# A change to a kernel

A Trainium2 kernel in raw Bass. Each change is traced through the code before it is run; then its result is given, and at the end why.

## The inputs

From the reference program:

~~~python
kernel_name = 'mk_cond_resid_d4_seqx_r8_0f8b9c'
~~~

The reference program's inputs, by name, type and shape:

~~~text
x: float32 [8, 128, 512]
itok_B_0_23: int32 [8]
itok_B_0_15: int32 [8]
itok_B_3_7: int32 [8]
itok_Bx16_0_63: int32 [8, 16]
itok_B_207_1644: int32 [8]
L0_cond_W: float32 [512, 512]
L0_cond_b: float32 [512]
L0_cond_lora_As: float32 [32, 512, 16]
L0_cond_lora_Bs: float32 [32, 16, 512]
L1_cond_weight: float32 [16, 512, 512]
L2_cond_A: float32 [8, 512, 16]
L2_cond_B: float32 [8, 16, 512]
L3_cond_Wq: float32 [4096, 512]
L3_cond_Wk: float32 [1024, 512]
L3_cond_Wv: float32 [1024, 512]
L3_cond_Wo: float32 [512, 4096]
L3_cond_q_norm_w: float32 [128]
L3_cond_k_norm_w: float32 [128]
L3_cond_k_cache: float32 [64, 32, 8, 128]
L3_cond_v_cache: float32 [64, 32, 8, 128]
~~~

## The kernel

This version passes the check below. Parts that the changes do not touch are left out, as marked.

~~~python
from contextlib import ExitStack
import numpy as np
import concourse.bass as bass
from concourse import mybir
ALU = mybir.AluOpType
ACT = mybir.ActivationFunctionType
F32 = mybir.dt.float32
F32R = mybir.dt.float32r
I32 = mybir.dt.int32
P = 128
B = 8
HID = 512
# ... lines 13 to 25 left out
UNITS = HK * B
# ... lines 27 to 30 left out
BLOCK = 32
NB = P // BLOCK
# ... lines 33 to 43 left out
def build(nc, x, x_t, ids0, ids1, ids2, table, lens, w0_t, bias0, lora_a, lora_b, w1_t, w2_b, w2_a,
          w_qkvo, q_norm, k_norm, k_rows, v_rows, inv_freq, row_in_table, ident_in, out):
    ctx = ExitStack()
    with ctx:
# ... lines 48 to 71 left out
        blocks_dram = nc.dram_tensor("blocks_placed", [2 * NB, BLOCK, NB, CH * 2 * BLOCK], F32).ap()
# ... lines 73 to 163 left out
        with ExitStack() as p2:
# ... lines 165 to 181 left out
            blocks = sb("blocks", [P, 2, NB, CH, 2, BLOCK], scope=p2)
            prob_t = sb("prob_t", [P, NB * CH * GROUP * BLOCK], scope=p2)
# ... lines 184 to 208 left out
            blocks_out, pt_in = psem("blocks_out"), psem("pt_in")
            pv_done, ot_hi_out, ot_lo_out = psem("pv_done"), psem("ot_hi_out"), psem("ot_lo_out")
            out_proj, y_added, out_in = psem("out_proj"), psem("y_added"), psem("out_in")
            last_turned, last_kept_act, last_kept_dve = psem("last_turned"), psem("last_kept_act"), psem("last_kept_dve")
# ... lines 213 to 217 left out
            def turned_probs(c, pair):
                return prob_t[:, :].rearrange("p (t a c h q) -> p t h a c q", t=2, a=NB, c=CH, h=2)[:, pair, :, :, c, :]
            def send_blocks(issuer, pair):
                issuer.dma_start(blocks_dram[pair * NB:(pair + 1) * NB, :, :, :].rearrange("a i j r -> (a i) (j r)"),
                                 blocks[:, pair, :, :, :, :].rearrange("p j c h q -> p (j c h q)")).then_inc(blocks_out, 16)
            def place_rows(issuer, j):
                issuer.dma_start(prob_t[j * BLOCK:(j + 1) * BLOCK, :].rearrange("p (a r) -> p a r", a=2 * NB),
                                 blocks_dram[:, :, j, :].rearrange("a i r -> i a r")).then_inc(pt_in, 16)
# ... lines 226 to 234 left out
            with nc.Block() as block:
                @block.sync
                def _(sp):
# ... lines 238 to 242 left out
                        if not first:
                            sp.dma_start(xbt[:, at, :], one(x_t, e)).then_inc(xt_in[at], 16)
                        id0 = sp.value_load(ids[0:1, 0, bass.ds(e, 1)], min_val=0, max_val=SLOTS0 - 1)
                        sp.dma_start(a0[:, at, :, :], one(lora_a, id0)).then_inc(ab0_in[at], 16)
                        if not first:
                            sp.wait_ge(b0_lo_out, e - 1)
                            sp.nop(nofuse=True)
                        for row in (HIGH, LOW, AGAIN):
                            sp.dma_start(b0[row:row + RANK, at, :], one(lora_b, id0)).then_inc(ab0_in[at], 16)
                        if not first:
                            sp.wait_ge(x1_out, e - 1)
                            sp.nop(nofuse=True)
                        sp.dma_start(xb[:, at, :], one(x, e)).then_inc(x_in[at], 16)
                    def second_weights(i, s, first=False):
                        e, at = 2 * i + s, slot(s)
                        if not first:
                            sp.wait_ge(l1_done, e - 1)
                            sp.nop(nofuse=True)
                        id1 = sp.value_load(ids[0:1, 1, bass.ds(e, 1)], min_val=0, max_val=SLOTS1 - 1)
                        sp.dma_start(w1[:, at, :, :], one(w1_t, id1)).then_inc(w1_in[at], 16)
                    def third_adapter(i, s, first=False):
                        e, at = 2 * i + s, slot(s)
                        if not first:
                            sp.wait_ge(l2_done, e - 1)
                            sp.nop(nofuse=True)
                        id2 = sp.value_load(ids[0:1, 2, bass.ds(e, 1)], min_val=0, max_val=SLOTS2 - 1)
                        sp.dma_start(b2[:, at, :, :], one(w2_b, id2)).then_inc(ab2_in[at], 16)
                        for row in (HIGH, LOW, AGAIN):
                            sp.dma_start(a2[row:row + RANK, at, :], one(w2_a, id2)).then_inc(ab2_in[at], 16)
                    sp.dma_start(xbt[:, 0, :], one(x_t, 0)).then_inc(xt_in[0], 16)
                    for k in range(KT):
                        sp.dma_start(w0_raw[:, k, :], w0_t[:, k, :]).then_inc(w0_in[k], 16)
                    sp.dma_start(xbt[:, 1, :], one(x_t, 1)).then_inc(xt_in[1], 16)
                    sp.wait_ge(stacks_set, 1)
                    for at in (0, 1):
                        for row in (HIGH, LOW, AGAIN):
                            sp.dma_start(b0[row + RANK:row + RANK + 1, at, :], bias0).then_inc(bias_in, 16)
                    sp.wait_ge(ids_in, 16)
                    first_input(0, 0, first=True)
                    sp.dma_start(ids[:, 1, :], ids1).then_inc(other_ids_in, 16)
                    sp.dma_start(ids[:, 2, :], ids2).then_inc(other_ids_in, 16)
                    sp.dma_start(ident[:, :], ident_in).then_inc(ident_in_place, 16)
                    sp.wait_ge(other_ids_in, 32)
                    second_weights(0, 0, first=True)
                    first_input(0, 1, first=True)
                    def layers(i, s, input_next=True, weights_next=True, first=False, start=False):
                        if input_next:
                            first_input(i, s + 2)
                        if weights_next:
                            second_weights(i, s + 1, first=start)
                        third_adapter(i, s, first=first)
                    layers(0, 0, first=True, start=True)
                    layers(0, 1, first=True)
                    with sp.Fori(1, B // 2 - 1) as i:
                        layers(i, 0)
                        layers(i, 1)
                    sp.wait_ge(xt_stored, 16)
                    sp.dma_start(x_s[:, :, :].bitcast(F32), xt_dram[0:1, :, :, :].rearrange("a p s c -> p (a s) c")).then_inc(x_s_in, 16)
                    layers(B // 2 - 1, 0, input_next=False)
                    layers(B // 2 - 1, 1, input_next=False, weights_next=False)
                    def next_input(u):
                        sp.wait_ge(kv_proj, u)
                        sp.nop(nofuse=True)
                        sp.dma_start(x_s[:, :, :].bitcast(F32), xt_dram[bass.ds(u & 7, 1), :, :, :].rearrange("a p s c -> p (a s) c")).then_inc(x_s_in, 16)
                    def next_weights(n):
                        sp.wait_ge(w_split, n + AHEAD)
                        sp.nop(nofuse=True)
                        sp.dma_start(w_raw[:, 0, :], w_qkvo[bass.ds(n + AHEAD, 1), :, :].rearrange("a p c -> p (a c)")).then_inc(w_raw_in, 16)
                    def place_blocks(n, first=False):
                        sp.wait_ge(blocks_turned, GROUP * n + 2)
                        sp.nop(nofuse=True)
                        if not first:
                            sp.wait_ge(pt_in, 16 * NB * n)
                            sp.nop(nofuse=True)
                        send_blocks(sp, 0)
                        sp.wait_ge(blocks_turned, GROUP * (n + 1))
                        sp.nop(nofuse=True)
                        send_blocks(sp, 1)
                        sp.wait_ge(blocks_out, 32 * (n + 1))
                        sp.nop(nofuse=True)
# ... lines 323 to 329 stand in the diff
                        sp.nop(nofuse=True)
                        sp.dma_start(out[bass.ds(u & 7, 1), :, :].rearrange("a p c -> p (a c)"),
                                     y[:, bass.ds(u & 7, 1), :].rearrange("p a c -> p (a c)")).then_inc(out_in, 16)
                    def step(n, inputs, weights, finished, placed=True, first=False):
                        if inputs:
                            next_input(n + 2)
                        if weights:
                            next_weights(n + 1)
                        if placed:
                            place_blocks(n, first)
                        if finished:
                            store_out(n - 2)
                    sp.wait_ge(xt_stored, 32)
                    next_input(1)
                    next_weights(0)
                    sp.wait_ge(xt_stored, 16 * B)
                    step(0, True, True, False, first=True)
                    with sp.Fori(1, UNITS - AHEAD - 1) as n:
                        step(n, True, True, False)
                    with sp.Fori(UNITS - AHEAD - 1, UNITS - B + 2) as n:
                        step(n, True, False, False)
                    with sp.Fori(UNITS - B + 2, UNITS - 2) as n:
                        step(n, True, False, True)
                    step(UNITS - 2, False, False, True)
                    step(UNITS - 1, False, False, True, placed=False)
                    store_out(UNITS - 2)
                    store_out(UNITS - 1)
                    sp.wait_ge(out_in, 16 * B)
                @block.gpsimd
                def _(pool):
                    steps = [0]
                    def step(ins):
                        steps[0] += 1
                        ins.then_inc(pool_step, 1)
                        pool.wait_ge(pool_step, steps[0])
                    nc.gpsimd.iota(pos[:, :], [[1, CCH], [CCH, P]], base=0, channel_multiplier=0,
                                   allow_small_or_imprecise_dtypes=True)
                    nc.gpsimd.memset(neg_half[:, :], -0.5)
                    pool.dma_start(len_i[:, :], lens.partition_broadcast(P)).then_inc(tables_in, 16)
                    pool.dma_start(freq[:, :], inv_freq.partition_broadcast(P)).then_inc(tables_in, 16)
                    pool.dma_start(tab_i[:, :], table).then_inc(tables_in, 16)
                    pool.dma_start(part_row[:, :], row_in_table).then_inc(tables_in, 16)
                    pool.dma_start(wq_row[:, :], q_norm.partition_broadcast(P)).then_inc(tables_in, 16)
                    pool.dma_start(wk_row[:, :], k_norm.partition_broadcast(P)).then_inc(tables_in, 16)
                    step(nc.gpsimd.iota(row_f[:, :], [[0, B]], base=0, channel_multiplier=1,
                                        allow_small_or_imprecise_dtypes=True))
                    pool.wait_ge(tables_in, 16 * 6)
                    step(nc.gpsimd.tensor_copy(len_f[:, :], len_i[:, :]))
                    step(nc.gpsimd.tensor_tensor(row_f[:, :], row_f[:, :], len_f[:, :], ALU.add))
                    step(nc.gpsimd.tensor_tensor(
                        ang, row_f[:, :].rearrange("p (b d) -> p b d", d=1).broadcast_to([P, B, D // 2]),
                        freq[:, :].rearrange("p (b d) -> p b d", b=1).broadcast_to([P, B, D // 2]), ALU.mult))
                    for quarter, arg in ((0, sin_arg), (1, cos_arg)):
                        step(nc.gpsimd.tensor_scalar(whole_turns, ang, 1.0 / TWO_PI, 0.25 * quarter, ALU.mult, ALU.add))
                        step(nc.gpsimd.tensor_scalar(whole_turns, whole_turns, ROUND_MAGIC, ROUND_MAGIC, ALU.add, ALU.subtract))
                        left = ang
                        for part in (TURN_A, TURN_B, TURN_C):
                            step(nc.gpsimd.tensor_scalar(taken, whole_turns, part, None, ALU.mult))
                            step(nc.gpsimd.tensor_tensor(arg, left, taken, ALU.subtract))
                            left = arg
                        step(nc.gpsimd.tensor_scalar(arg, arg, 0.5 * np.pi * quarter, PI_BELOW, ALU.add, ALU.min))
                        step(nc.gpsimd.tensor_scalar(arg, arg, -PI_BELOW, None, ALU.max))
                    nc.gpsimd.tensor_copy(wq_signed[:, 0:D // 2], wq_row[:, 0:D // 2])
                    nc.gpsimd.tensor_scalar(wq_signed[:, D // 2:], wq_row[:, D // 2:], -1.0, None, ALU.mult)
                    nc.gpsimd.tensor_copy(wk_signed[:, 0:D // 2], wk_row[:, 0:D // 2])
                    nc.gpsimd.tensor_scalar(wk_signed[:, D // 2:], wk_row[:, D // 2:], -1.0, None, ALU.mult).then_inc(arg_set, 1)
                    pool.wait_ge(row_id_set, 1)
                    for row, row_set, raw, rows, arrived in ((k_row, k_row_set, k_raw, k_rows, k_in), (v_row, v_row_set, v_raw, v_rows, v_in)):
                        nc.gpsimd.tensor_copy(row[:, :], row_id[:, 0:1]).then_inc(row_set, 1)
                        pool.wait_ge(row_set, 1)
                        nc.gpsimd.indirect_dma_start(
                            raw[:, :], None, rows, bass.IndirectOffsetOnAxis(row[:, 0:1], axis=0)).then_inc(arrived, 16)
                    def load_chunk(j, at):
                        pool.dma_start(w_raw[:, at, :], one(w_qkvo, 2 * j + at)).then_inc(w_first_in[at], 16)
                    def split_chunk(j, at):
                        c = 2 * j + at
                        pool.wait_ge(w_first_in[at], 16 * (j + 1))
                        pool.nop(nofuse=True)
                        weight_high(nc.gpsimd.tensor_copy, c, w_raw[:, at, :]).then_inc(w_rounded, 1)
                        pool.wait_ge(w_rounded, c + 1)
# ... lines 410 to 434 left out
                    def next_values(u):
                        pool.wait_ge(pv_done, 2 * u)
# ... lines 437 to 445 left out
                    def move_new_value(u, values):
                        pool.wait_ge(vn_out, u + 1)
                        if values:
                            pool.wait_ge(pv_done, 2 * u)
# ... lines 450 to 458 left out
                    def last_values(u):
                        pool.wait_ge(pv_done, 2 * (u - 1))
# ... lines 461 to 494 left out
                def _(act):
# ... lines 496 to 550 left out
                        t = 2 * i + s
                        if t2:
                            second_turned(t - 1, first=second)
                        first_turned(t, first=first)
                        if t3:
                            third_turned(t - 2, first=third)
                        if t2:
                            last_factor_high(i, s - 1, first=second)
                        if h0_next:
                            first_factor_high(i, s + 1)
                        if t2:
                            second_low_rank(t - 1, first=second)
                        if h0_next:
                            lora_high(t + 1, beside=t if t2 else None)
                        if input_next:
                            input_high(i, s + 2)
                        if t3:
                            store(t - 2)
                    input_high(0, 0, first=True)
                    for k in range(KT):
                        act.wait_ge(w0_in[k], 16)
                        copy(w0_hi[:, k, :], w0_raw[:, k, :]).then_inc(w0_hi_out, 1)
                    first_factor_high(0, 0, first=True)
                    lora_high(0, first=True)
                    input_high(0, 1)
                    layers(0, 0, t2=False, t3=False, first=True)
                    layers(0, 1, t3=False, second=True)
                    layers(1, 0, third=True)
                    layers(1, 1)
                    layers(2, 0)
                    act.wait_ge(arg_set, 1)
                    nc.scalar.activation(sin_t[:, :, :], sin_arg, ACT.Sin)
                    nc.scalar.activation(cos_t[:, :, :], cos_arg, ACT.Sin).then_inc(trig_done, 1)
                    layers(2, 1)
                    layers(B // 2 - 1, 0, input_next=False)
                    second_turned(B - 2)
                    first_turned(B - 1)
                    third_turned(B - 3)
                    last_factor_high(B // 2 - 1, 0)
                    store(B - 3)
                    nc.scalar.activation(exp_warm[:, :], ident[:, 0:1], ACT.Exp)
                    def copy(dst, src):
                        return nc.scalar.activation(dst, src, ACT.Copy)
                    def square(src, h):
                        nc.scalar.activation(junk[:, h, :], src, ACT.Square, accum_out=sq[:, h:h + 1]).then_inc(sq_done, 1)
                    def query_squares(u, heads, first=False):
                        act.wait_ge(q_rotated, u + 1)
                        if not first:
                            act.wait_ge(var_done, u)
                        for h in heads:
                            square(ps_q[:, h * D:(h + 1) * D], h)
                    def key_squares(u):
                        act.wait_ge(kv_proj, u + 1)
                        square(ps_kv[:, 0:D], GROUP)
                    def scale_key(u):
                        act.wait_ge(key_summed, u + 1)
                        act.wait_ge(rstd_done, u + 1)
                        nc.scalar.activation(rot[:, GROUP, :], key_sum[:, :], ACT.Copy, scale=rstd[:, GROUP:GROUP + 1]).then_inc(key_scaled, 1)
                    def cached_high(u, first=False, bank=ps_x[:, :]):
                        act.wait_ge(kc_turned, u + 1)
                        if not first:
                            act.wait_ge(scores, GROUP * (u - 1))
                        copy(keys_of(kt_hi, u, 0, CACHE), bank).then_inc(kc_hi_out, 1)
                    def rotated_high(u):
                        act.wait_ge(rot_turned, u + 1)
                        copy(qt_hi[:, :], ps_q[:, :])
                        copy(keys_of(kt_hi, u, CACHE, KEYS), ps_kv[:, 2 * D:3 * D]).then_inc(qt_hi_out, 1)
                    def out_high(u, pair, first=False):
                        act.wait_ge(pv_done, 2 * u + pair + 1)
                        if not first:
                            act.wait_ge(out_proj, u)
                        copy(ot_hi[:, pair * PAIR:(pair + 1) * PAIR], ps_o[pair][:, 0:PAIR]).then_inc(ot_hi_out, 1)
                    def new_value(u, first=False):
                        if not first:
                            act.wait_ge(vn_moved, u - 1)
                        copy(next_value(u), ps_kv[:, D:2 * D]).then_inc(vn_out, 1)
                    def exps(n, h):
                        act.wait_ge(low_done, GROUP * n + h + 1)
                        nc.scalar.activation(prob[:, h, :], prob[:, h, :], ACT.Exp, bias=low[:, h:h + 1], scale=-1.0,
                                             accum_out=total[:, h:h + 1]).then_inc(exp_done, 1)
# ... lines 631 to 650 stand in the diff
                        normalize(n, 1)
                        if not last:
                            query_squares(n + 1, range(GROUP))
                            key_squares(n + 1)
                            new_value(n + 1, first=not out)
                        if third:
                            third_turned(B - 1)
                            store(B - 1)
                        exps(n, 2)
                        exps(n, 3)
                        if not last:
                            scale_key(n + 1)
                        normalize(n, 2)
                        normalize(n, 3)
                        if not last:
                            cached_high(n + 1, first=not out)
                            rotated_high(n + 1)
                        if last:
                            keep_turned(0, 0, 1)
                            keep_turned(0, 2, 3)
                        if out:
                            out_high(n - 1, 0, first=not head)
                    query_squares(0, range(GROUP), first=True)
                    key_squares(0)
                    new_value(0, first=True)
                    second_low_rank(B - 2)
                    scale_key(0)
                    last_factor_high(B // 2 - 1, 1)
                    cached_high(0, first=True, bank=ps_s[:, 0:512])
                    rotated_high(0)
                    second_turned(B - 1)
                    third_turned(B - 2)
                    second_low_rank(B - 1)
                    store(B - 2)
                    step(0, False, head=False, out=False, third=True)
                    step(1, False, head=False)
                    step(2, False, first=True)
                    with act.Fori(3, UNITS - 1) as n:
                        step(n, False)
                    step(UNITS - 1, True)
                    out_high(UNITS - 2, 1)
                    keep_turned(1, 0, 4)
                    out_high(UNITS - 1, 0)
                    out_high(UNITS - 1, 1)
                @block.tensor
                def _(pe):
                    def turn(dst, src, done):
                        for k in range(KT):
                            mm = nc.tensor.transpose(dst[:, k * P:(k + 1) * P], src[:, k * P:(k + 1) * P], ident[:, :])
                        mm.then_inc(done, 1)
                    def three(dst, lhs, rhs, first, final):
                        (lh, ll), (rh, rl) = lhs, rhs
                        nc.tensor.matmul(dst, lh, rh, start=first, stop=False)
                        nc.tensor.matmul(dst, lh, rl, start=False, stop=False)
                        return nc.tensor.matmul(dst, ll, rh, start=False, stop=final)
                    def base(e, at, first=False, free=None):
                        pe.wait_ge(xt_lo_out, e + 1)
                        if free is not None:
                            pe.wait_ge(x1_out, free)
                        for k in range(KT):
                            if first:
                                pe.wait_ge(w0_lo_out, k + 1)
                            cut = slice(k * P, (k + 1) * P)
                            mm = three(ps_l0[at][:, :], (xbt_hi[:, cut], xbt_lo[:, cut]), (w0_hi[:, k, :], w0_lo[:, k, :]), k == 0, False)
                        mm.then_inc(base_done, 1)
                    def lora_in(i, s):
                        at = slot(s)
                        pe.wait_ge(ab0_in[at], 64 * turns_of_slot(i, s))
                        for k in range(KT):
                            mm = nc.tensor.matmul(ps_h0, a0[:, at, k, :], xbt[:, at, k * P:(k + 1) * P],
                                                  start=(k == 0), stop=(k == KT - 1))
                        mm.then_inc(h0_done, 1)
                    def lora_out(e, at):
                        pe.wait_ge(h0_lo_out, e + 1)
                        pe.wait_ge(b0_lo_out, e + 1)
                        nc.tensor.matmul(ps_l0[at][:, :], h0[:, :], b0_split, start=False, stop=True).then_inc(l0_done, 1)
                    def layer_1(i, s):
                        at = slot(s)
                        pe.wait_ge(w1_in[at], 16 * turns_of_slot(i, s))
                        pe.wait_ge(t1_out, 2 * i + s + 1)
# ... lines 731 to 816 left out
                    def values(u, first=False, beside=False):
# ... lines 818 to 823 left out
                        pe.wait_ge(pt_in, 16 * NB * (u + 1))
                        if not first:
                            pe.wait_ge(ot_lo_out, 2 * u)
                        for pair in (0, 1):
# ... lines 828 to 833 left out
                            mm.then_inc(pv_done, 1)
# ... lines 835 to 845 left out
                    def last_values():
# ... lines 847 to 850 left out
                        for pair in (0, 1):
# ... lines 852 to 860 left out
                            mm.then_inc(pv_done, 1)
# ... lines 862 to 929 left out
                def _(dve):
# ... lines 931 to 1086 left out
                    def keep_turned(pair, i, turned):
                        dve.wait_ge(last_turned, turned)
                        dve.wait_ge(blocks_out, 32 * (UNITS - 1))
# ... lines 1090 to 1094 left out
                    def turn_blocks(n, h, first=False):
                        dve.wait_ge(prob_done, GROUP * n + h + 1)
                        if h == 0 and not first:
                            dve.wait_ge(blocks_out, 32 * n)
                        nc.vector.transpose(blocks[:, h // 2, :, :, h % 2, :].rearrange("p j c q -> p c j q"),
                                            prob[:, h, :].rearrange("p (c j k) -> p c j k", c=CH, j=NB)).then_inc(blocks_turned, 1)
                    def step(n, weights, last, head=True, out=True, first=False):
                        if head:
# ... lines 1103 to 1130 left out
                        if head:
# ... lines 1132 to 1175 left out
                    step(0, True, False, head=False, out=False, first=True)
                    step(1, True, False, head=False)
# ... lines 1178 to 1247 left out
~~~

## The check

Each version is built for the chip and then run in the instruction-level simulator with its race detector on. The run must end, and the outputs must be finite and agree with the reference within bounds. A version can fail by a data race, a semaphore race, a deadlock, NaN or inf, wrong values, a read of memory that it has not written, or a refusal by the build. The simulator fills memory that was never written with NaN and refuses most reads of bytes that still belong to an earlier tile.

## Change 1, to the kernel above

~~~diff
--- before.py
+++ after.py
@@ -323,7 +323,7 @@
                         if not first:
                             sp.wait_ge(pv_done, 2 * n)
                             sp.nop(nofuse=True)
-                        for j in range(NB // 2):
+                        for j in range(NB):
                             place_rows(sp, j)
                     def store_out(u):
                         sp.wait_ge(y_added, u + 1)
@@ -631,20 +631,12 @@
                     def normalize(n, h):
                         act.wait_ge(inv_done, GROUP * n + h + 1)
                         nc.scalar.activation(prob[:, h, :], prob[:, h, :], ACT.Copy, scale=inv[:, h:h + 1]).then_inc(prob_done, 1)
-                    def place_rest(n, first=False):
-                        act.wait_ge(blocks_out, 32 * (n + 1))
-                        if not first:
-                            act.wait_ge(pv_done, 2 * n)
-                        for j in range(NB // 2, NB):
-                            place_rows(act, j)
                     def keep_turned(pair, i, turned):
                         act.wait_ge(last_turned, turned)
                         copy(last_home(pair, i), last_banks[pair][i]).then_inc(last_kept_act, 1)
                     def step(n, last, head=True, out=True, first=False, third=False):
                         if head:
                             out_high(n - 2, 1, first=first)
-                        if out:
-                            place_rest(n - 1, first=not head)
                         exps(n, 0)
                         exps(n, 1)
                         normalize(n, 0)
~~~

### Trace

1. Hunk 1: `for j in range(NB // 2)` becomes `range(NB)` on the sync queue, so rows j = 0..3 of `prob_t` (NB = 128/32 = 4) are placed by `sp`, each adding 16 to `pt_in`. Hunk 2: `place_rest` goes from ScalarE, with `act.wait_ge(blocks_out, 32 * (n + 1))`, `act.wait_ge(pv_done, 2 * n)` and the two DMAs for j = 2, 3. Also in hunk 2: the call `place_rest(n - 1, first=not head)` goes from the ACT step.

2. Does `pt_in` still reach its counts? Unit n formerly added 2·16 from `sp` and 2·16 from `act`; now it adds 4·16 = 64 from `sp`. The PE wait `16 * NB * (u + 1)` is 64 for u = 0 and 128 for u = 1. The next `send_blocks` waits for 64·n. Each is a full total of all DMAs issued so far, which is the only kind of value that the Trainium skill says proves landing. The counts agree.

3. Which units are placed? ACT ran `place_rest(n - 1)` for n = 1..UNITS-1, hence units 0..UNITS-2. `sp` calls `place_blocks` for 0..UNITS-2 and has `placed=False` for UNITS-1. No unit is lost or doubled.

4. May `sp` write rows 64..127 of `prob_t`? Before the loop it waits `blocks_out >= 32 * (n + 1)`, so both stores to `blocks_dram` have landed, and `pv_done >= 2 * n`, so the values of unit n-1 are finished. For n = 0 no reader precedes; for n = 1 the value is 2; for n = UNITS-2 it is 2·(UNITS-2). These are the same thresholds ACT had. Rows j·32..j·32+31 are disjoint, and the call is the same HWDGE form on a queue that already used it.

5. Can the longer sync queue lock up? Its waits and their order are unchanged; only two more DMA issues stand at the end of `place_blocks`. ACT loses two waits, which cannot create a cycle. PE still gets its 64 per unit. No hang follows.

6. The removed waits also ordered ACT's later work. In the steady loop `exps(n, h)` and `normalize(n, h)` touch `prob`, gated by `low_done` and `inv_done`; `blocks_out` concerns DMA reads of `blocks`, which these do not touch. `out_high(n - 2, 1)` carries its own `pv_done` wait. Nothing there needed `blocks_out`.

7. The last step is different. With n = UNITS-1 ACT formerly waited `blocks_out >= 32 * (UNITS - 1)` at its top, and later ran `keep_turned(0, 0, 1)` and `keep_turned(0, 2, 3)`. Its body has only `act.wait_ge(last_turned, turned)` and then writes `last_home(pair, i)`. The VectorE twin has `dve.wait_ge(last_turned, turned)` and additionally `dve.wait_ge(blocks_out, 32 * (UNITS - 1))`. That second wait is what a writer into `blocks` needs while `send_blocks` of unit UNITS-2 may still be reading it. The definition of `last_home` is left out, but the twin's wait points at `blocks`, now unused by the last unit because it is not placed.

8. Does anything else order ACT behind those DMA reads? The step's first call, `out_high(UNITS - 3, 1)`, waits `pv_done >= 2·(UNITS-2)`, which concerns unit UNITS-3 and so only older stores. `out_high(UNITS - 2, 0)`, which would imply `pt_in` and thus `blocks_out`, comes after both copies. `prob_done` of the last unit comes from ACT itself, no longer gated. VectorE's last `turn_blocks` wait is `32 * (UNITS - 2)`, one unit short. The remaining path is PE's `last_turned`; PE's order of the last transposes against `values(UNITS - 2)` is left out. If the values came first, VectorE's extra wait would be redundant, which speaks against it.

9. A store of unit UNITS-2 could thus still read `blocks` while ACT overwrites it. The wait that had covered ACT was the one in the deleted helper.

10. Placement, counts and progress all hold. The fault most supported is the final unit's ACT copy into `last_home`, unordered with the `send_blocks` read of `blocks`; a race detector would be expected to report that before wrong values are compared. The uncertainty lies in the unseen home and PE order.

Verdict before the run: it fails with a data race (chance of passing: 24 in 100).

### Result

The version failed with a data race.

~~~text
RaceCondition: Single-core race (core 0)
WRITE(blocks) without proper synchronization with prior op READ(blocks) that updates blocks_out to 2000, but this WRITE only waited on blocks_out >= 1984. The prior op is SDMA packets on HWDGE queue of SP (qSPDynamicHW) engines 0,1,2,3,4,5,6,7,8,9,10,11,12,13,14,15 (#596 on engine 0).
Prior Instruction I-669 :  SP DMACopy out=[dt.float32@blocks_placed_set:[[1280, 128], [1, 1280]]] in=[dt.float32@blocks_set:[[2560, 128], [1, 1280]]] queue=qSPDynamicHW mode=Copy oob_is_err=True cce_op=AluOpType.bypass single_packet=False ant_dge_precooked=True  update:S[blocks_out]+=16
Current Instruction I-1587 : ACT Activation wait:S[last_turned]>=1 out=[dt.float32@blocks_set:[[2560, 128], [1, 512]]] in=[dt.float32@ps_q_set:[[512, 128], [1, 512]], 0, 1, 0] func=ActivationFunctionType.Copy  update:S[last_kept_act]++1
~~~

## Trying a fix

Step 7 found it: ACT's `keep_turned` writes `blocks` with only `last_turned` >= 1 waited for. The 2000 is the first store of unit 62 (32·62 + 16, UNITS = 64); the 1984 waited for ends at unit 61. The deleted `place_rest` had waited for 2016 = 32·(UNITS - 1).

~~~diff
--- before.py
+++ after.py
@@ -634,4 +634,5 @@
                     def keep_turned(pair, i, turned):
                         act.wait_ge(last_turned, turned)
+                        act.wait_ge(blocks_out, 32 * (UNITS - 1))
                         copy(last_home(pair, i), last_banks[pair][i]).then_inc(last_kept_act, 1)
                     def step(n, last, head=True, out=True, first=False, third=False):
~~~

The wait for 2016 needs both stores of unit 62, so every DMA read of `blocks` has landed before ACT's copies, those of pair 1 included. The count is the final one, since unit 63 sends no blocks, and ACT formerly waited for it earlier in the same step, so a deadlock is unlikely. The risk left is some other ordering that the removed waits gave to unprinted code. Chance of passing: 92 in 100.

The patched version passed the check.

The run confirms that the added wait for 2016 removes the race without a deadlock; the patched version was not run on a chip. It cures the fault and keeps all placements on `sp`. ACT's first copies can no longer overlap the last two stores. For `keep_turned(1, 0, 4)` the order already came from `out_high(UNITS - 2, 1)`, so the wait adds nothing there. No other printed place needs mending.

## Why change 1 failed

In the passing kernel ACT's last step called `place_rest(n - 1, first=not head)` before the copies, and queue order carried its `blocks_out` wait over to them. The message shows the missing wait, and the Trainium skill gives the rule: engines synchronize only through semaphores, and only the full count of a DMA means that all its data landed.

On a chip the copy could overwrite bytes that the store has not yet read and so damage the placed probabilities (not run).

The trace in hindsight. The forecast before the first run was right. Step 7 decided it, by setting ACT's `keep_turned` beside the VectorE twin that has `dve.wait_ge(blocks_out, 32 * (UNITS - 1))`; steps 8 and 9 followed the lost wait to the race. Step 7 inferred that `last_home` lies in `blocks`, its definition being left out; the message confirms it for this copy. Step 8 judged PE's order from the twin's wait; the failing run settles that waiting on `last_turned` >= 1 does not cover the unit-62 store, and the patched version passes with the twin's wait on ACT.

To carry over. When DMAs move from one engine's queue to another, list the semaphore waits that leave with them, and check each later read or write on the old engine, and on engines that its semaphores release, above all in the final step where a buffer gets a new use, for a wait it had borrowed.
